# A change to a kernel

A Trainium2 kernel in Tile for eight cores. Each change is traced through the code before it is run; then its result is given, and at the end why.

## The inputs

From the reference program:

~~~python
kernel_name = 'mk_adj_resnorm_d2_adj_r2_654072'
~~~

The reference program's inputs, by name, type and shape, before any split over the cores:

~~~text
x: bfloat16 [64, 128, 64]
adj: bfloat16 [64, 128, 128]
L0_gnn_W1: bfloat16 [150, 64]
L0_gnn_b1: bfloat16 [64]
L0_gnn_W2: bfloat16 [64, 64]
L0_gnn_b2: bfloat16 [64]
L1_gnn_weight: bfloat16 [4, 1, 64, 64]
L1_gnn_bias: bfloat16 [1, 1, 64]
~~~

## The kernel

This version passes the check below. Parts that the changes do not touch are left out, as marked.

~~~python
import numpy as np
import ml_dtypes
from concourse import bass, mybir
F32 = mybir.dt.float32
BF = mybir.dt.bfloat16
F16 = mybir.dt.float16
ACT = mybir.ActivationFunctionType
ALU = mybir.AluOpType
AX = mybir.AxisListType
LN2 = float(np.log(2.0))
G = 8
THR = (-1.0, 8.0, 12.0, 16.0, 24.0, 32.0, 1.0e9)
def input_shard_spec():
    c = ("core_a", "core_b", "hbm")
    return {"x": (c, None, None), "adj": (c, None, None)}
def _bf(a):
    return np.asarray(a, np.float32).astype(ml_dtypes.bfloat16)
def _consts():
    ident = np.eye(128, dtype=np.float32)
    i64 = np.zeros((128, 64), np.float32)
    i64[np.arange(128), np.arange(128) % 64] = 1
    tri = (np.arange(128)[:, None] < np.arange(128)[None, :]).astype(np.float32)
    ones = np.ones((128, 128), np.float32)
# ... lines 24 to 40 left out
    carg = carg.reshape(64, 2560)
    cb = _bf(np.concatenate([ident, i64, tri, ones, row0], 1))
    selg = np.zeros((128, 1024), np.float16)
    for g in range(8):
        selg[g, g * 128:(g + 1) * 128] = 1
    iota = np.tile(np.arange(512, dtype=np.float16), (128, 1))
    ch = np.concatenate([np.eye(128, dtype=np.float16), iota, selg], 1)
    cf = np.zeros((128, 184), np.float32)
    k = np.arange(150, dtype=np.float64)
    e0 = np.exp(-0.1 * k * k)
# ... lines 51 to 61 left out
class _Own:
    def __init__(self, pool, suffix):
        self.pool, self.suffix = pool, suffix
    def tile(self, shape, dtype, name):
        return self.pool.tile(shape, dtype, name=name + self.suffix)
def kernel(tc, ins, outs):
    nc = tc.nc
    V, S, P, T, D = nc.vector, nc.scalar, nc.gpsimd, nc.tensor, nc.sync
# ... lines 70 to 72 left out
    ch_d = nc.inline_tensor(chn, name="ch_tab")
    cf_d = nc.inline_tensor(cfn, name="cf_tab")
    with (
        tc.sbuf_pool(name="cst", bufs=1) as cst,
        tc.sbuf_pool(name="wk", bufs=1) as wk,
        tc.sbuf_pool(name="rot", bufs=3) as rot,
# ... lines 79 to 83 left out
    ):
        bank = (bk0, bk1, bk2, bk3)
        fl = lambda t: t.rearrange("p a f -> p (a f)")
        mm = lambda o, l, r, st: T.matmul(o, lhsT=l, rhs=r, start=st, stop=False, skip_group_check=True)
        A = wk.tile([128, G, 128], BF, name="A")
        ld = lambda e, a, b: e.dma_start(out=A[:, a:b, :], in_=ins["adj"][a:b].rearrange("g n m -> n g m"))
        CB = cst.tile([128, cbn.shape[1]], BF, name="CB")
        CA = cst.tile([128, 20, 128], BF, name="CA")
        CF = cst.tile([128, cfn.shape[1]], F32, name="CF")
        CH = cst.tile([128, chn.shape[1]], F16, name="CH")
# ... lines 94 to 96 left out
        D.dma_start(out=CB[:, 0:128], in_=cb_d[:, 0:128])
# ... lines 98 to 100 left out
        D.dma_start(out=CF[:, 32:88], in_=cf_d[:, 32:88])
        D.dma_start(out=CB[:, 192:448], in_=cb_d[:, 192:448])
        D.dma_start(out=CH[:, 128:640], in_=ch_d[:, 128:640])
        lca(D, 16, 20)
        D.dma_start(out=CF[:, 0:32], in_=cf_d[:, 0:32])
        D.dma_start(out=CF[:, 88:184], in_=cf_d[:, 88:184])
        DS = wk.tile([128, 7, 128], BF, name="DS")
        WZ = wk.tile([128, 384], BF, name="WZ")
# ... lines 109 to 112 left out
        warm = pbig.tile([128, 2, 512], F32, name="warm", tag="big")
        for i in range(10):
            T.matmul(warm[:, i % 2, 0:384], lhsT=WZ[:, 0:128], rhs=WZ[:], start=True, stop=True)
        FI = wk.tile([128, 7, 8], BF, name="FI")
        c8 = wk.tile([128, 8], BF, name="c8")
        V.memset(c8[:], 8.0)
        W1b = cst.tile([128, 2, 128], BF, name="W1b")
        P.memset(W1b[:], 0.0)
        ident = CB[:, 0:128]
        I64 = CB[:, 128:192]
        tri = CB[:, 192:320]
        ones = CB[:, 320:448]
        row0 = CB[:, 448:576]
        ident16 = CH[:, 0:128]
        iota16 = CH[:, 128:640]
        selg = lambda g: CH[0:8, 640 + 128 * g:768 + 128 * g]
        sq = [wk.tile([128, 16], F32, name=f"sq{c}") for c in range(7)]
        TS = [wk.tile([128, 128], BF, name=f"TS{c}") for c in range(7)]
        pTs = [None] * 7
        def clamp(out, src, E=V):
            E.tensor_scalar(out=out, in0=src, scalar1=-4.0, scalar2=19.0, op0=ALU.max, op1=ALU.min)
        def square(c, E=V):
            d = DS[:, c, 32:48]
            E.tensor_tensor(out=sq[c][:], in0=d, in1=d, op=ALU.mult)
            E.tensor_tensor(out=DS[:, c, 0:16], in0=d, in1=d, op=ALU.mult)
        def low(c, E=V):
            E.tensor_tensor(out=DS[:, c, 16:32], in0=sq[c][:], in1=DS[:, c, 0:16], op=ALU.subtract)
        def turn(c):
            pTs[c] = bank[(0, 1, 2, 3, 1, 2, 3)[c]].tile([128, 128], BF, name=f"pT{c}", tag="b")
            T.transpose(out=pTs[c][:], in_=DS[:, c, :], identity=ident)
        def store(c):
            V.tensor_copy(out=TS[c][:], in_=pTs[c][:])
        top8 = wk.tile([128, G, 8], BF, name="top8")
        A8 = wk.tile([128, G, 128], BF, name="A8")
# ... lines 147 to 150 left out
        NB = 7
        width = [512] * 6 + [384]
        EA = wk.tile([128, NB, 4, 512], BF, name="EA")
        EB = wk.tile([128, NB, 512], BF, name="EB")
        held = {}
        def arg(c, j):
            pa = held[c, j] = pbig.tile([128, 2, 512], F32, name="pa", tag="big")
            for i in range(width[c] // 128):
                for h in range(2):
                    T.matmul(pa[:, h, 128 * i:128 * i + 128], lhsT=CA[:, 4 * (2 * j + h) + i, :], rhs=TS[c][:],
                             start=True, stop=True, skip_group_check=True)
        def ex(c, j):
            n = width[c]
            S.activation(out=EA[:, c, 2 * j:2 * j + 2, 0:n], in_=held[c, j][:, :, 0:n], func=ACT.Exp)
        def arg_tail(cs):
            pb = held[cs] = pbig.tile([128, 2, 512], F32, name="pb", tag="big")
            for u, c in enumerate(cs):
                for i in range(width[c] // 128):
                    T.matmul(pb[:, u, 128 * i:128 * i + 128], lhsT=CA[:, 16 + i, :], rhs=TS[c][:],
                             start=True, stop=True, skip_group_check=True)
        def ex_tail(cs):
            n = max(width[c] for c in cs)
            S.activation(out=EB[:, cs[0]:cs[-1] + 1, 0:n], in_=held[cs][:, 0:len(cs), 0:n], func=ACT.Exp)
        D.dma_start(out=CH[:, 0:128], in_=ch_d[:, 0:128])
        D.dma_start(out=CH[0:8, 640:1664], in_=ch_d[0:8, 640:1664])
        D.dma_start(out=CB[:, 128:192], in_=cb_d[:, 128:192])
        D.dma_start(out=CB[:, 448:], in_=cb_d[:, 448:])
        W1a = cst.tile([128, 64], BF, name="W1a")
        D.dma_start(out=W1a[:], in_=ins["L0_gnn_W1"][0:128, :])
        W1c = cst.tile([22, 64], BF, name="W1c")
        D.dma_start(out=W1c[:], in_=ins["L0_gnn_W1"][128:150, :])
        for q in range(4):
            D.dma_start(out=W1b[32 * q:32 * q + 22, q // 2, 64 * (q % 2):64 * (q % 2) + 64], in_=ins["L0_gnn_W1"][128:150, :])
        b1 = cst.tile([128, 1], BF, name="b1")
        b2 = cst.tile([128, 1], BF, name="b2")
        W2 = cst.tile([128, 64], BF, name="W2")
        WL = cst.tile([128, 4, 64], BF, name="WL")
# ... lines 188 to 191 left out
        b2r = cst.tile([1, 64], BF, name="b2r")
        D.dma_start(out=b2r[:], in_=ins["L0_gnn_b2"][:].rearrange("(o f) -> o f", o=1))
        X = wk.tile([128, G, 64], BF, name="X")
        D.dma_start(out=X[:], in_=ins["x"][:, :, :].rearrange("g n c -> n g c"))
        for h in (0, 64):
            D.dma_start(out=WL[h:h + 64, :, :], in_=ins["L1_gnn_weight"][:, 0, :, :].rearrange("k c o -> c k o"))
        bL = cst.tile([1, 64], BF, name="bL")
        D.dma_start(out=bL[:], in_=ins["L1_gnn_bias"][0, :, :])
        def hidden(c):
            n = width[c]
            pH = held["h", c] = pbig.tile([128, 2, 512], F32, name="pH", tag="big")
            for j in range(2):
                for h in range(2):
                    T.matmul(pH[64 * h:64 * h + 64, j, 0:n], lhsT=W1a[:], rhs=EA[:, c, 2 * j + h, 0:n], start=True, stop=False)
            for j in range(2):
                T.matmul(pH[:, j, 0:n], lhsT=W1b[64 * j:64 * j + 64, j, :], rhs=EB[64 * j:64 * j + 64, c, 0:n], start=False, stop=True)
        def hidden_act(c):
            n = width[c]
            h1 = held["h1", c] = wk.tile([128, 2, 512], BF, name=f"h1_{c}")
            S.activation(out=h1[:, :, 0:n], in_=held["h", c][:, :, 0:n], func=ACT.Softplus, bias=b1f[:])
        def feat(c):
            n = width[c]
            pG = held["g", c] = pbig.tile([128, 2, 512], F32, name="pG", tag="big")
            for j in range(2):
                for h in range(2):
                    T.matmul(pG[64 * j:64 * j + 64, h, 0:n], lhsT=W2[64 * h:64 * h + 64, :], rhs=held["h1", c][64 * h:64 * h + 64, j, 0:n],
                             start=True, stop=True)
        def feat_act(c):
            n = width[c]
            w2 = held["w", c] = wk.tile([128, 2, 512], BF, name=f"w2_{c}")
            S.activation(out=w2[:, :, 0:n], in_=held["g", c][:, :, 0:n], func=ACT.Softplus, bias=b2f[:])
        with tc.manual_schedule(engines={mybir.EngineType.Activation, mybir.EngineType.PE, mybir.EngineType.DVE, mybir.EngineType.Pool}):
            junk = rot.tile([128, 128], BF, name="junk")
            junkv = wk.tile([128, 16, 128], BF, name="junkv")
            deg = wk.tile([128, G], F32, name="deg")
            for g in range(4):
                S.activation(out=junk[:], in_=A[:, g, :], func=ACT.Sign, accum_out=deg[:, g:g + 1])
            cnt = lambda g: V.tensor_scalar(out=junkv[:, g, :], in0=A[:, g, :], scalar1=0.0, scalar2=None, op0=ALU.is_gt, op1=ALU.add,
                                            accum_out=deg[:, g:g + 1])
            sdeg = wk.tile([128, G], F32, name="sdeg")
# ... lines 232 to 251 left out
            dF = wk.tile([128, 6, 8], BF, name="dF")
# ... lines 253 to 257 left out
            pP = bk0.tile([128, 6, 8], F32, name="pP", tag="b")
# ... lines 259 to 265 left out
            dP = wk.tile([128, 6, 8], F32, name="dP")
            V.tensor_tensor(out=dP[:], in0=pP[:], in1=dF[:], op=ALU.mult)
            tot(0), tot(1)
            pos = wk.tile([128, 8], F32, name="pos")
# ... lines 270 to 274 left out
            PG = wk.tile([128, G, 512], BF, name="PG")
            pA = bk0.tile([128, 4, 128], F32, name="pA", tag="b")
            def onehot(g):
                (P if g in (6, 7) else V).tensor_scalar(out=PG[:, g, :], in0=iota16, scalar1=pos[:, g:g + 1], scalar2=None, op0=ALU.is_equal)
            def gather(g):
                for b in range(4):
                    mm(pA[:, b, :], PG[:, g, 128 * b:128 * b + 128], A8[:, g, :], g == 0 and b == 0)
# ... lines 282 to 284 left out
            gather(0)
            onehot(2), mr(3), onehot(3), store(3)
            arg_tail((0, 1))
            ex_tail((0, 1))
            gather(1), gather(2)
            mr(4), onehot(4), mr(5), onehot(5)
            arg(2, 0)
            ex(2, 0)
            gather(3), gather(4)
            mr(6), mr(7)
            pos16 = wk.tile([128, 8], F16, name="pos16")
            V.tensor_copy(out=pos16[:], in_=pos[:])
            arg(2, 1)
            ex(2, 1)
            gather(5), gather(6), gather(7)
            pp = bk2.tile([8, 128], F16, name="pp", tag="b")
# ... lines 301 to 303 left out
            over = wk.tile([128, 7, 8], BF, name="over")
            under = wk.tile([128, G, 128], BF, name="under")
            V.memset(over[:, 6, :], 0.0)
            V.tensor_scalar(out=under[:], in0=A[:], scalar1=0.0, scalar2=None, op0=ALU.is_lt, op1=ALU.add, accum_out=over[:, 6, 0:1])
            W1af = cst.tile([128, 64], F32, name="W1af")
            P.tensor_copy(out=W1af[:], in_=W1a[:])
            W1cf = cst.tile([22, 64], F32, name="W1cf")
            P.tensor_copy(out=W1cf[:], in_=W1c[:])
            W2f = cst.tile([64, 2, 64], F32, name="W2f")
            P.tensor_copy(out=W2f[:], in_=W2[0:64, :].unsqueeze(1).to_broadcast([64, 2, 64]))
            b1f = cst.tile([128, 1], F32, name="b1f")
            P.tensor_copy(out=b1f[:], in_=b1[:])
            onesf = cst.tile([64, 128], F32, name="onesf")
            P.memset(onesf[:], 1.0)
            b2p = cst.tile([1, 64], F32, name="b2p")
            P.tensor_copy(out=b2p[:], in_=b2r[:])
            WD = cst.tile([128, 4, 128], BF, name="WD")
            P.memset(WD[:], 0.0)
            bLr = cst.tile([128, 2, 64], BF, name="bLr")
            P.memset(bLr[:], 0.0)
            sd1 = wk.tile([128, G], F32, name="sd1")
            V.tensor_scalar(out=sd1[:], in0=sdeg[:], scalar1=1e-37, scalar2=None, op0=ALU.max)
            gt0 = wk.tile([128, G], F32, name="gt0")
            V.tensor_scalar(out=gt0[:], in0=sdeg[:], scalar1=0.0, scalar2=-1.0, op0=ALU.is_gt, op1=ALU.mult)
            dpw = wk.tile([128, G], F32, name="dpw")
            P.tensor_tensor(out=dpw[:], in0=sd1[:], in1=CF[:, 9:17], op=ALU.pow)
            ndinv = wk.tile([128, G], F32, name="ndinv")
            P.tensor_tensor(out=ndinv[:], in0=dpw[:], in1=gt0[:], op=ALU.mult)
            Sd = wk.tile([128, G, 64], F32, name="Sd")
            dinv = wk.tile([128, G], F32, name="dinv")
            Bn = wk.tile([128, G, 128], BF, name="Bn")
            for h in range(2):
                P.tensor_tensor(out=Bn[:, 4 * h:4 * h + 4, :], in0=A[:, 4 * h:4 * h + 4, :],
                                in1=ndinv[:, 4 * h:4 * h + 4].unsqueeze(2).to_broadcast([128, 4, 128]), op=ALU.mult)
            ez = wk.tile([128, G], F32, name="ez")
            V.tensor_scalar(out=ez[:], in0=sdeg[:], scalar1=0.0, scalar2=-1.0, op0=ALU.is_equal, op1=ALU.mult)
            V.tensor_scalar(out=ez[:], in0=ez[:], scalar1=1.0, scalar2=None, op0=ALU.add)
            dg = wk.tile([128, G, 128], BF, name="dg")
            P.tensor_tensor(out=dg[:], in0=ident.unsqueeze(1).to_broadcast([128, 8, 128]),
                            in1=ez[:].unsqueeze(2).to_broadcast([128, 8, 128]), op=ALU.mult)
            P.memset(Sd[:], 1.0 - 128.0 * LN2)
            arg(3, 0)
            ex(3, 0)
# ... lines 347 to 350 left out
            rk = wk.tile([128, 4, 8], BF, name="rk")
            for b in range(4):
                V.max(out=rk[:, b, :], in_=pA[:, b, :])
            deep = wk.tile([128, 6, 8], BF, name="deep")
            Aw = wk.tile([128, 128], BF, name="Aw")
# ... lines 356 to 371 left out
            posT = wk.tile([8, 128], F16, name="posT")
            V.tensor_copy(out=posT[:], in_=pp[:])
            keepwarm = bk0.tile([128, 384], F32, name="keepwarm", tag="b")
            def hot(n):
                for _ in range(n):
                    T.matmul(keepwarm[:], lhsT=WZ[:, 0:128], rhs=WZ[:], start=True, stop=True)
# ... lines 378 to 387 left out
            V.tensor_scalar(out=dinv[:], in0=ndinv[:], scalar1=-1.0, scalar2=None, op0=ALU.mult)
            LT = wk.tile([128, G, 128], BF, name="LT")
            Ln = wk.tile([128, G, 128], BF, name="Ln")
            L2 = wk.tile([128, G, 128], BF, name="L2")
            L3 = wk.tile([128, G, 128], BF, name="L3")
            half = lambda h: range(4 * h, 4 * h + 4)
            def flip(h, src, name):
                pB = held[name, h] = bank[h].tile([128, 4, 128], BF, name=f"{name}{h}", tag="b")
                for j, g in enumerate(half(h)):
                    T.transpose(out=pB[:, j, :], in_=src[:, g, :], identity=ident)
            def lap(h):
                for j, g in enumerate(half(h)):
                    V.scalar_tensor_tensor(out=LT[:, g, :], in0=held["pB", h][:, j, :], scalar=dinv[:, g:g + 1],
                                           in1=dg[:, g, :], op0=ALU.mult, op1=ALU.add)
            def power(h, src):
                p2 = held["p2", h] = bank[h].tile([128, 4, 128], F32, name=f"p2{h}", tag="b")
                for j, g in enumerate(half(h)):
                    T.matmul(p2[:, j, :], lhsT=Ln[:, g, :], rhs=src[:, g, :], start=True, stop=True, skip_group_check=True)
            def keep(h, dst, name):
                V.tensor_copy(out=dst[:, 4 * h:4 * h + 4, :], in_=held[name, h][:])
            nxt(2)
            V.tensor_scalar(out=over[:, 5, :], in0=deg[:], scalar1=64.0, scalar2=None, op0=ALU.is_gt)
            cw = wk.tile([128, 5, 8], F32, name="cw")
# ... lines 411 to 417 left out
            arg_tail((4, 5))
            hot(3)
# ... lines 420 to 422 left out
            z0 = wk.tile([64, 1], F32, name="z0")
            b2f = cst.tile([128, 1], F32, name="b2f")
            for a in range(2):
                clamp(dv[64 * a:64 * a + 64, :, 0], deep[0:64, 1, 4 * a:4 * a + 4])
            nxt(3), deal(0)
            drop(3), deal(1)
            nxt(4)
            drop(4), deal(2)
            nxt(5), deal(3)
            posb = wk.tile([128, 1024], F16, name="posb")
            def spread(h):
                pq = bk3.tile([128, 512], F32, name="pq", tag="b")
                for g in range(4):
                    T.matmul(pq[:, 128 * g:128 * g + 128], lhsT=selg(4 * h + g), rhs=posT[:], start=True, stop=True)
                V.tensor_copy(out=posb[:, 512 * h:512 * h + 512], in_=pq[:])
            TSd = wk.tile([128, 128], BF, name="TSd")
            DSd = wk.tile([128, 128], BF, name="DSd")
            EAd = wk.tile([128, 5, 512], BF, name="EAd")
            sqd = wk.tile([128, 16], F32, name="sqd")
            P.memset(DSd[:], 0.0)
            P.memset(DSd[:, 48:51], 1.0)
            def dense(i0):
                one = lambda name: bk2.tile([128, 512], F32, name=name, tag="b")
                for c in range(4):
                    clamp(DSd[:, 32:48].rearrange("p (j g k) -> p g j k", j=2, g=2),
                          A[:, 2 * c:2 * c + 2, bass.ds(i0, 8)].rearrange("p g (j k) -> p g j k", j=2))
                    d = DSd[:, 32:48]
                    V.tensor_tensor(out=sqd[:], in0=d, in1=d, op=ALU.mult)
                    V.tensor_tensor(out=DSd[:, 0:16], in0=d, in1=d, op=ALU.mult)
                    V.tensor_tensor(out=DSd[:, 16:32], in0=sqd[:], in1=DSd[:, 0:16], op=ALU.subtract)
                    pt = bk2.tile([128, 128], BF, name="ptd", tag="b")
                    T.transpose(out=pt[:], in_=DSd[:], identity=ident)
                    V.tensor_copy(out=TSd[:], in_=pt[:])
                    for q in range(5):
                        pa = one("pad")
                        for i in range(4):
                            T.matmul(pa[:, 128 * i:128 * i + 128], lhsT=CA[:, 4 * q + i, :], rhs=TSd[:], start=True, stop=True, skip_group_check=True)
                        S.activation(out=EAd[:, q, :], in_=pa[:], func=ACT.Exp)
                    hd = rot.tile([128, 2, 512], BF, name="hd")
                    for j in range(2):
                        ph = one("phd")
                        for h in range(2):
                            T.matmul(ph[64 * h:64 * h + 64, :], lhsT=W1a[:], rhs=EAd[:, 2 * j + h, :], start=True, stop=False)
                        T.matmul(ph[:], lhsT=W1b[64 * j:64 * j + 64, j, :], rhs=EAd[64 * j:64 * j + 64, 4, :], start=False, stop=True)
                        S.activation(out=hd[:, j, :], in_=ph[:], func=ACT.Softplus, bias=b1f[:])
                    wd = rot.tile([128, 2, 512], BF, name="wd")
                    for h in range(2):
                        pg = one("pgd")
                        for j in range(2):
                            T.matmul(pg[64 * j:64 * j + 64, :], lhsT=W2[64 * h:64 * h + 64, :], rhs=hd[64 * h:64 * h + 64, j, :], start=True, stop=True)
                        S.activation(out=wd[:, h, :], in_=pg[:], func=ACT.Softplus, bias=b2f[:])
                    ac = bk2.tile([128, 2, 64], F32, name="acd", tag="b")
                    for k in range(4):
                        for h in range(2):
                            mm(ac[:, h, :], wd[:, h, 128 * k:128 * k + 128], I64, k == 0 and h == 0)
                    V.tensor_tensor(out=Sd[:, 2 * c:2 * c + 2, :], in0=Sd[:, 2 * c:2 * c + 2, :], in1=ac[:], op=ALU.add)
            square(6), low(6)
            turn(6)
            store(6)
            arg(6, 0)
            ex(6, 0)
            spread(0)
            arg(6, 1)
            ex(6, 1)
            arg_tail((6,))
            pf = bk2.tile([128, 57], F32, name="pf", tag="b")
            mm(pf[:, 56:57], fl(W2f[:]), CF[0:64, 2:3], True)
            mm(pf[:, 0:56], ones, fl(over[:]), False)
            ex_tail((6,))
            V.tensor_tensor(out=b2f[:], in0=pf[:, 56:57], in1=b2[:], op=ALU.add)
            pfs = wk.tile([128, 1], F32, name="pfs")
            V.tensor_reduce(out=pfs[:], in_=pf[:, 0:56], axis=AX.X, op=ALU.add)
            flag = wk.tile([128, 1], mybir.dt.int32, name="flag")
            V.tensor_scalar(out=flag[:], in0=pfs[:], scalar1=0.5, scalar2=None, op0=ALU.is_gt)
            nf = wk.tile([128, 1], F32, name="nf")
            V.tensor_scalar(out=nf[:], in0=pfs[:], scalar1=0.5, scalar2=None, op0=ALU.is_lt)
            I64n = wk.tile([128, 64], BF, name="I64n")
            V.tensor_scalar(out=I64n[:], in0=I64, scalar1=nf[:], scalar2=None, op0=ALU.mult)
            spread(1)
            PT = wk.tile([128, 4, 1024], BF, name="PT")
            def spot(b, E=V):
                E.tensor_scalar(out=PT[:, b, :], in0=posb[:], scalar1=CF[:, 5 + b:6 + b], scalar2=None, op0=ALU.is_equal)
            flip(0, Bn, "pB")
            lap(0)
            flip(1, Bn, "pB")
            p0 = bk3.tile([64, 1], F32, name="p0", tag="b")
            T.matmul(p0[:], lhsT=W1af[:], rhs=CF[:, 0:1], start=True, stop=False)
            T.matmul(p0[:], lhsT=W1cf[:], rhs=CF[0:22, 1:2], start=False, stop=True)
            ET = mybir.EngineType
            run = nc.values_load(flag[0:1, 0:1], engines=[ET.Activation, ET.PE, ET.DVE, ET.Pool, ET.SP], min_val=0, max_val=1)
            with tc.If(run > 0):
                with tc.For_i(0, 128, 8) as i0:
                    dense(i0)
            hidden(4)
            hidden_act(4)
            hidden(5)
            hidden_act(5)
            S.activation(out=z0[:], in_=p0[:], func=ACT.Softplus, bias=b1f[0:64, :])
            lap(1)
            flip(0, LT, "pN")
            keep(0, Ln, "pN")
            feat(4)
            feat_act(4)
            z0b = wk.tile([64, 128], F32, name="z0b")
            V.tensor_scalar(out=z0b[:], in0=onesf[:], scalar1=z0[:], scalar2=-LN2, op0=ALU.mult, op1=ALU.add)
            flip(1, LT, "pN")
            keep(1, Ln, "pN")
            hidden(6)
            hidden_act(6)
            p1 = bk3.tile([128, 64], F32, name="p1", tag="b")
            T.matmul(p1[:], lhsT=z0b[:], rhs=W2f[:, 0, :], start=True, stop=False)
            T.matmul(p1[:], lhsT=onesf[0:1, :], rhs=b2p[:], start=False, stop=True)
            power(0, LT)
            keep(0, L2, "p2")
            feat(5)
            feat_act(5)
            f0 = wk.tile([128, 64], F32, name="f0")
            S.activation(out=f0[:], in_=p1[:], func=ACT.Softplus)
            power(1, LT)
            keep(1, L2, "p2")
            spot(0), spot(1), spot(2), spot(3, P)
            WC = cst.tile([128, 4, 64], BF, name="WC")
            P.tensor_tensor(out=WC[:, 0, :], in0=WL[:, 0, :], in1=WL[:, 2, :], op=ALU.subtract)
            w3t = cst.tile([128, 64], F32, name="w3t")
# ... lines 547 to 553 left out
            ce = wk.tile([128, 8], F32, name="ce")
# ... lines 555 to 558 left out
            EE = wk.tile([128, G, 64], F32, name="EE")
            V.tensor_tensor(out=EE[:], in0=ce[:].unsqueeze(2).to_broadcast([128, 8, 64]),
                            in1=f0[:].unsqueeze(1).to_broadcast([128, 8, 64]), op=ALU.mult)
            Eh = wk.tile([128, G, 64], BF, name="Eh")
            V.tensor_tensor(out=EE[:], in0=EE[:], in1=Sd[:], op=ALU.add)
            V.tensor_copy(out=Eh[:], in_=EE[:])
            El = wk.tile([128, G, 64], BF, name="El")
            V.tensor_tensor(out=El[:], in0=EE[:], in1=Eh[:], op=ALU.subtract)
            accC = bk3.tile([128, 4, 64], F32, name="accC", tag="b")
            hidden(0)
            hidden_act(0)
# ... lines 570 to 573 left out
            feat(6)
            feat_act(6)
# ... lines 576 to 580 left out
            hidden(1)
            hidden_act(1)
            power(0, L2)
            keep(0, L3, "p2")
# ... lines 585 to 587 left out
            for j in range(2):
                for a in range(2):
                    mm(accC[0:64, 0, :], w6[:, j, 64 * a:64 * a + 64], I64, False)
                for a in range(8):
                    mm(accC[0:32, 0, :], w6[:, j, 128 + 32 * a:160 + 32 * a], I64, False)
            power(1, L2)
            sC = wk.tile([128, 4, 64], BF, name="sC")
            V.tensor_scalar(out=sC[:], in0=accC[:], scalar1=nf[:], scalar2=None, op0=ALU.mult)
            keep(1, L3, "p2")
            mine = wk.tile([128, G, 64], BF, name="mine")
            class Pair:
                def __init__(self, c):
                    self.c = c
                    self.gs = slice(2 * c, 2 * c + 2)
                    self.own = _Own(wk, f"_{c}")
                def first(self):
                    c = self.c
                    self.acc = bank[c].tile([128, 2, 64], F32, name="acc", tag="b")
                    for j in range(2):
                        for b in range(4):
                            g = 2 * c + j
                            mm(self.acc[:, j, :], PT[:, b, 128 * g:128 * g + 128], sC[:, b, :], j == 0 and b == 0)
                    for e in (Eh, El):
                        mm(fl(self.acc[:]), ident, fl(e[:, self.gs, :]), False)
                def red(self):
                    for k in range(4):
                        for j in range(2):
                            mm(self.acc[:, j, :], held["w", self.c][:, j, 128 * k:128 * k + 128], I64n[:], False)
                def stats(self, src, which):
                    st = self.own.tile([128, 2, 6], F32, name=f"st{which}")
                    mv = self.own.tile([128, 2, 2], F32, name=f"mv{which}")
                    ve = self.own.tile([128, 2], F32, name=f"ve{which}")
                    rs = self.own.tile([128, 2], F32, name=f"rs{which}")
                    for j in range(2):
                        V.bn_stats(out=st[:, j, :], in_=src[:, j, :])
                    for j in range(2):
                        V.bn_aggr(out=mv[:, j, :], in_=st[:, j, :])
                    V.tensor_scalar(out=ve[:], in0=mv[:, :, 1], scalar1=1e-5, scalar2=None, op0=ALU.add)
                    P.tensor_tensor(out=rs[:], in0=ve[:], in1=CF[:, 17:19], op=ALU.pow)
                    self.mv, self.rs = mv, rs
                def prod(self):
                    self.xp = self.own.tile([128, 2, 64], F32, name="xp")
                    V.tensor_tensor(out=self.xp[:], in0=self.acc[:], in1=X[:, self.gs, :], op=ALU.mult)
                def norm1(self):
                    self.x1b = self.own.tile([128, 2, 64], BF, name="x1b")
                    for j in range(2):
                        V.tensor_scalar(out=self.x1b[:, j, :], in0=self.xp[:, j, :], scalar1=self.mv[:, j, 0:1],
                                        scalar2=self.rs[:, j:j + 1], op0=ALU.subtract, op1=ALU.mult)
                    self.pX = bank[self.c].tile([128, 128], BF, name="pX", tag="b")
                    T.transpose(out=self.pX[:], in_=fl(self.x1b[:]), identity=ident)
                def xT_(self):
                    self.xT = self.own.tile([128, 128], BF, name="xT")
                    V.tensor_copy(out=self.xT[:], in_=self.pX[:])
                    if self.c >= 2:
                        pZ = pbig.tile([128, 2, 512], F32, name="pZ", tag="big")
                        self.pU, self.po = pZ[:, 0, 0:384], pZ[:, 1, 0:128]
                    else:
                        self.pU = bank[self.c].tile([128, 384], F32, name="pU", tag="b")[:]
                    T.matmul(self.pU, lhsT=self.xT[:], rhs=fl(WD[:, 1:4, :]), start=True, stop=True, skip_group_check=True)
                def ucopy(self):
                    self.U = self.own.tile([128, 3, 2, 64], BF, name="U")
                    Uf = self.U[:].rearrange("p k j f -> p (k j f)")
                    if self.c >= 2:
                        S.activation(out=Uf, in_=self.pU, func=ACT.Identity)
                    else:
                        V.tensor_copy(out=Uf, in_=self.pU)
                def cheb(self):
                    if self.c < 2:
                        self.po = bank[self.c].tile([128, 128], F32, name="po", tag="b")[:]
                    mm(self.po, self.xT[:], WD[:, 0, :], True)
                    mm(self.po, row0, fl(bLr[:]), False)
                    mm(self.po, ident, fl(self.x1b[:]), False)
                    for kk, Lk in enumerate((LT, L2, L3)):
                        for j in range(2):
                            mm(self.po[:, 64 * j:64 * j + 64], Lk[:, 2 * self.c + j, :], self.U[:, kk, j, :], False)
                    self.pv = self.po.rearrange("p (j f) -> p j f", j=2)
                def out_stats(self):
                    self.stats(self.pv, 1)
                def norm2(self, js=(0, 1), eng="a"):
                    if eng == "a":
                        nm = self.own.tile([128, 2], F32, name="nm")
                        V.scalar_tensor_tensor(out=nm[:], in0=self.mv[:, :, 0], scalar=-1.0, in1=self.rs[:], op0=ALU.mult, op1=ALU.mult)
                    for j in js:
                        o = mine[:, 2 * self.c + j, :]
                        if eng == "a":
                            S.activation(out=o, in_=self.pv[:, j, :], func=ACT.Identity, scale=self.rs[:, j:j + 1], bias=nm[:, j:j + 1])
                        else:
                            V.tensor_scalar(out=o, in0=self.pv[:, j, :], scalar1=self.mv[:, j, 0:1], scalar2=self.rs[:, j:j + 1],
                                            op0=ALU.subtract, op1=ALU.mult)
            p = [Pair(c) for c in range(4)]
            s1 = lambda q: (q.prod(), q.stats(q.xp, 0))
            hidden(2)
            hidden_act(2)
            p[0].first()
            feat(1)
            feat_act(1)
            p[0].red()
            s1(p[0])
            hidden(3)
            hidden_act(3)
            p[1].first(), p[2].first(), p[3].first()
            p[0].norm1()
            feat(2)
            feat_act(2)
            p[1].red()
            p[0].xT_()
            s1(p[1])
            feat(3)
            feat_act(3)
            p[0].ucopy()
# ... lines 698 to 723 left out
        recv = [wk.tile([128, 8, 64 * (b - a)], BF, name=f"every{a}") for a, b in parts]
# ... lines 725 to 735 left out
~~~

## The check

Each version is built for the chip and then run in the instruction-level simulator with its race detector on. The run must end, and the outputs must be finite and agree with the reference within bounds. A version can fail by a data race, a semaphore race, a deadlock, NaN or inf, wrong values, a read of memory that it has not written, or a refusal by the build. The simulator fills memory that was never written with NaN and refuses most reads of bytes that still belong to an earlier tile. Tile gives a tile its slot at its first write; tiles of one tag take their slots in the order in which the code first writes them, while other ready work may be reordered; a deadlock over slots is found when the kernel is built. The race detector takes semaphore waits and drains, with what follows from them, as order. Queue order serves between TensorE's matmuls and transposes, except in the row-tile case below; on another engine it does not order a compute instruction's write after an earlier compute instruction's read, whatever the distance. It also counts as data races, when nothing orders them, two engines on one PSUM bank and 32-partition quadrant, reads included; two matmuls from different row tiles of one tiling mode into one bank and quadrant; and two Pool instructions in which different Q7 cores both read or both write the same 16 partitions, the cores being counted from each operand's start partition. A wait on an engine's compute instruction covers its earlier compute instructions. Most reads of SBUF or PSUM bytes last written under another tensor's name are refused, padding included.

## Change 1, to the kernel above

~~~diff
--- before.py
+++ after.py
@@ -40,11 +40,8 @@
                 carg[48:51, blk, col] = quad[:, ks]
     carg = carg.reshape(64, 2560)
     cb = _bf(np.concatenate([ident, i64, tri, ones, row0], 1))
-    selg = np.zeros((128, 1024), np.float16)
-    for g in range(8):
-        selg[g, g * 128:(g + 1) * 128] = 1
     iota = np.tile(np.arange(512, dtype=np.float16), (128, 1))
-    ch = np.concatenate([np.eye(128, dtype=np.float16), iota, selg], 1)
+    ch = np.concatenate([np.eye(128, dtype=np.float16), iota], 1)
     cf = np.zeros((128, 184), np.float32)
     k = np.arange(150, dtype=np.float64)
     e0 = np.exp(-0.1 * k * k)
@@ -72,6 +69,7 @@
     ca_d = nc.inline_tensor(can, name="ca_tab")
     ch_d = nc.inline_tensor(chn, name="ch_tab")
     cf_d = nc.inline_tensor(cfn, name="cf_tab")
+    pos_d = nc.dram_tensor("pos_d", [8, 128], F16)
     with (
         tc.sbuf_pool(name="cst", bufs=1) as cst,
         tc.sbuf_pool(name="wk", bufs=1) as wk,
@@ -125,7 +123,6 @@
         row0 = CB[:, 448:576]
         ident16 = CH[:, 0:128]
         iota16 = CH[:, 128:640]
-        selg = lambda g: CH[0:8, 640 + 128 * g:768 + 128 * g]
         sq = [wk.tile([128, 16], F32, name=f"sq{c}") for c in range(7)]
         TS = [wk.tile([128, 128], BF, name=f"TS{c}") for c in range(7)]
         pTs = [None] * 7
@@ -172,7 +169,6 @@
             n = max(width[c] for c in cs)
             S.activation(out=EB[:, cs[0]:cs[-1] + 1, 0:n], in_=held[cs][:, 0:len(cs), 0:n], func=ACT.Exp)
         D.dma_start(out=CH[:, 0:128], in_=ch_d[:, 0:128])
-        D.dma_start(out=CH[0:8, 640:1664], in_=ch_d[0:8, 640:1664])
         D.dma_start(out=CB[:, 128:192], in_=cb_d[:, 128:192])
         D.dma_start(out=CB[:, 448:], in_=cb_d[:, 448:])
         W1a = cst.tile([128, 64], BF, name="W1a")
@@ -226,6 +222,9 @@
             deg = wk.tile([128, G], F32, name="deg")
             for g in range(4):
                 S.activation(out=junk[:], in_=A[:, g, :], func=ACT.Sign, accum_out=deg[:, g:g + 1])
+            under = wk.tile([128, G, 128], BF, name="under")
+            below = wk.tile([128, 1], F32, name="below")
+            S.activation(out=under[:], in_=A[:], func=ACT.Relu, scale=-1.0, accum_out=below[:])
             cnt = lambda g: V.tensor_scalar(out=junkv[:, g, :], in0=A[:, g, :], scalar1=0.0, scalar2=None, op0=ALU.is_gt, op1=ALU.add,
                                             accum_out=deg[:, g:g + 1])
             sdeg = wk.tile([128, G], F32, name="sdeg")
@@ -282,29 +281,43 @@
             onehot(6), onehot(7)
             onehot(0), onehot(1), store(2)
             turn(3)
+            arg_tail((0, 1))
+            ex_tail((0, 1))
             gather(0)
             onehot(2), mr(3), onehot(3), store(3)
-            arg_tail((0, 1))
-            ex_tail((0, 1))
+            arg(2, 0)
+            ex(2, 0)
             gather(1), gather(2)
             mr(4), onehot(4), mr(5), onehot(5)
-            arg(2, 0)
-            ex(2, 0)
-            gather(3), gather(4)
+            arg(2, 1)
+            ex(2, 1)
             mr(6), mr(7)
+            gather(3), gather(6)
+            arg(3, 0)
+            ex(3, 0)
+            gather(4), gather(5), gather(7)
             pos16 = wk.tile([128, 8], F16, name="pos16")
             V.tensor_copy(out=pos16[:], in_=pos[:])
-            arg(2, 1)
-            ex(2, 1)
-            gather(5), gather(6), gather(7)
             pp = bk2.tile([8, 128], F16, name="pp", tag="b")
             T.transpose(out=pp[:], in_=pos16[:], identity=ident16)
             for g in range(2, G):
                 tot(g)
-            over = wk.tile([128, 7, 8], BF, name="over")
-            under = wk.tile([128, G, 128], BF, name="under")
-            V.memset(over[:, 6, :], 0.0)
-            V.tensor_scalar(out=under[:], in0=A[:], scalar1=0.0, scalar2=None, op0=ALU.is_lt, op1=ALU.add, accum_out=over[:, 6, 0:1])
+            over = wk.tile([128, 8, 8], BF, name="over")
+            V.memset(over[:, 7, :], 0.0)
+            sd1 = wk.tile([128, G], F32, name="sd1")
+            V.tensor_scalar(out=sd1[:], in0=sdeg[:], scalar1=1e-37, scalar2=None, op0=ALU.max)
+            gt0 = wk.tile([128, G], F32, name="gt0")
+            V.tensor_scalar(out=gt0[:], in0=sdeg[:], scalar1=0.0, scalar2=-1.0, op0=ALU.is_gt, op1=ALU.mult)
+            dpw = wk.tile([128, G], F32, name="dpw")
+            P.tensor_tensor(out=dpw[:], in0=sd1[:], in1=CF[:, 9:17], op=ALU.pow)
+            ndinv = wk.tile([128, G], F32, name="ndinv")
+            P.tensor_tensor(out=ndinv[:], in0=dpw[:], in1=gt0[:], op=ALU.mult)
+            Sd = wk.tile([128, G, 64], F32, name="Sd")
+            dinv = wk.tile([128, G], F32, name="dinv")
+            Bn = wk.tile([128, G, 128], BF, name="Bn")
+            for h in range(2):
+                P.tensor_tensor(out=Bn[:, 4 * h:4 * h + 4, :], in0=A[:, 4 * h:4 * h + 4, :],
+                                in1=ndinv[:, 4 * h:4 * h + 4].unsqueeze(2).to_broadcast([128, 4, 128]), op=ALU.mult)
             W1af = cst.tile([128, 64], F32, name="W1af")
             P.tensor_copy(out=W1af[:], in_=W1a[:])
             W1cf = cst.tile([22, 64], F32, name="W1cf")
@@ -321,29 +334,7 @@
             P.memset(WD[:], 0.0)
             bLr = cst.tile([128, 2, 64], BF, name="bLr")
             P.memset(bLr[:], 0.0)
-            sd1 = wk.tile([128, G], F32, name="sd1")
-            V.tensor_scalar(out=sd1[:], in0=sdeg[:], scalar1=1e-37, scalar2=None, op0=ALU.max)
-            gt0 = wk.tile([128, G], F32, name="gt0")
-            V.tensor_scalar(out=gt0[:], in0=sdeg[:], scalar1=0.0, scalar2=-1.0, op0=ALU.is_gt, op1=ALU.mult)
-            dpw = wk.tile([128, G], F32, name="dpw")
-            P.tensor_tensor(out=dpw[:], in0=sd1[:], in1=CF[:, 9:17], op=ALU.pow)
-            ndinv = wk.tile([128, G], F32, name="ndinv")
-            P.tensor_tensor(out=ndinv[:], in0=dpw[:], in1=gt0[:], op=ALU.mult)
-            Sd = wk.tile([128, G, 64], F32, name="Sd")
-            dinv = wk.tile([128, G], F32, name="dinv")
-            Bn = wk.tile([128, G, 128], BF, name="Bn")
-            for h in range(2):
-                P.tensor_tensor(out=Bn[:, 4 * h:4 * h + 4, :], in0=A[:, 4 * h:4 * h + 4, :],
-                                in1=ndinv[:, 4 * h:4 * h + 4].unsqueeze(2).to_broadcast([128, 4, 128]), op=ALU.mult)
-            ez = wk.tile([128, G], F32, name="ez")
-            V.tensor_scalar(out=ez[:], in0=sdeg[:], scalar1=0.0, scalar2=-1.0, op0=ALU.is_equal, op1=ALU.mult)
-            V.tensor_scalar(out=ez[:], in0=ez[:], scalar1=1.0, scalar2=None, op0=ALU.add)
-            dg = wk.tile([128, G, 128], BF, name="dg")
-            P.tensor_tensor(out=dg[:], in0=ident.unsqueeze(1).to_broadcast([128, 8, 128]),
-                            in1=ez[:].unsqueeze(2).to_broadcast([128, 8, 128]), op=ALU.mult)
             P.memset(Sd[:], 1.0 - 128.0 * LN2)
-            arg(3, 0)
-            ex(3, 0)
             arg(3, 1)
             ex(3, 1)
             arg_tail((2, 3))
@@ -371,6 +362,9 @@
             low(5)
             posT = wk.tile([8, 128], F16, name="posT")
             V.tensor_copy(out=posT[:], in_=pp[:])
+            D.dma_start(out=pos_d[:, :], in_=posT[:])
+            posb = wk.tile([128, 1024], F16, name="posb")
+            D.dma_start(out=posb[:], in_=pos_d[:, :].rearrange("g p -> (g p)").partition_broadcast(128))
             keepwarm = bk0.tile([128, 384], F32, name="keepwarm", tag="b")
             def hot(n):
                 for _ in range(n):
@@ -385,7 +379,6 @@
             hot(2)
             ex(5, 0)
             drop(1)
-            V.tensor_scalar(out=dinv[:], in0=ndinv[:], scalar1=-1.0, scalar2=None, op0=ALU.mult)
             LT = wk.tile([128, G, 128], BF, name="LT")
             Ln = wk.tile([128, G, 128], BF, name="Ln")
             L2 = wk.tile([128, G, 128], BF, name="L2")
@@ -398,7 +391,7 @@
             def lap(h):
                 for j, g in enumerate(half(h)):
                     V.scalar_tensor_tensor(out=LT[:, g, :], in0=held["pB", h][:, j, :], scalar=dinv[:, g:g + 1],
-                                           in1=dg[:, g, :], op0=ALU.mult, op1=ALU.add)
+                                           in1=ident, op0=ALU.mult, op1=ALU.add)
             def power(h, src):
                 p2 = held["p2", h] = bank[h].tile([128, 4, 128], F32, name=f"p2{h}", tag="b")
                 for j, g in enumerate(half(h)):
@@ -406,6 +399,8 @@
             def keep(h, dst, name):
                 V.tensor_copy(out=dst[:, 4 * h:4 * h + 4, :], in_=held[name, h][:])
             nxt(2)
+            V.tensor_scalar(out=over[:, 6, :], in0=sdeg[:], scalar1=0.0, scalar2=None, op0=ALU.is_le)
+            V.tensor_scalar(out=over[:, 7, 0:1], in0=below[:], scalar1=0.0, scalar2=None, op0=ALU.is_gt)
             V.tensor_scalar(out=over[:, 5, :], in0=deg[:], scalar1=64.0, scalar2=None, op0=ALU.is_gt)
             cw = wk.tile([128, 5, 8], F32, name="cw")
             V.tensor_tensor(out=cw[:], in0=pos[:].unsqueeze(1).to_broadcast([128, 5, 8]),
@@ -415,8 +410,10 @@
             arg(5, 1)
             hot(2)
             ex(5, 1)
+            flip(0, Bn, "pB")
             arg_tail((4, 5))
-            hot(3)
+            flip(1, Bn, "pB")
+            hot(1)
             ex_tail((4, 5))
             dv = DS[:, 6, 32:48].rearrange("p (q i) -> p q i", i=4)
             deal = lambda a: clamp(dv[32 * a:32 * a + 32, :, 1:3], deep[0:32, 2 + a, :].rearrange("p (q i) -> p q i", i=2))
@@ -424,23 +421,17 @@
             b2f = cst.tile([128, 1], F32, name="b2f")
             for a in range(2):
                 clamp(dv[64 * a:64 * a + 64, :, 0], deep[0:64, 1, 4 * a:4 * a + 4])
-            nxt(3), deal(0)
-            drop(3), deal(1)
-            nxt(4)
-            drop(4), deal(2)
-            nxt(5), deal(3)
-            posb = wk.tile([128, 1024], F16, name="posb")
-            def spread(h):
-                pq = bk3.tile([128, 512], F32, name="pq", tag="b")
-                for g in range(4):
-                    T.matmul(pq[:, 128 * g:128 * g + 128], lhsT=selg(4 * h + g), rhs=posT[:], start=True, stop=True)
-                V.tensor_copy(out=posb[:, 512 * h:512 * h + 512], in_=pq[:])
             TSd = wk.tile([128, 128], BF, name="TSd")
             DSd = wk.tile([128, 128], BF, name="DSd")
             EAd = wk.tile([128, 5, 512], BF, name="EAd")
             sqd = wk.tile([128, 16], F32, name="sqd")
             P.memset(DSd[:], 0.0)
             P.memset(DSd[:, 48:51], 1.0)
+            def isolate():
+                ez = wk.tile([128, G], F32, name="ez")
+                V.tensor_scalar(out=ez[:], in0=sdeg[:], scalar1=0.0, scalar2=-1.0, op0=ALU.is_equal, op1=ALU.mult)
+                for g in range(G):
+                    V.scalar_tensor_tensor(out=LT[:, g, :], in0=ident, scalar=ez[:, g:g + 1], in1=LT[:, g, :], op0=ALU.mult, op1=ALU.add)
             def dense(i0):
                 one = lambda name: bk2.tile([128, 512], F32, name=name, tag="b")
                 for c in range(4):
@@ -476,71 +467,44 @@
                         for h in range(2):
                             mm(ac[:, h, :], wd[:, h, 128 * k:128 * k + 128], I64, k == 0 and h == 0)
                     V.tensor_tensor(out=Sd[:, 2 * c:2 * c + 2, :], in0=Sd[:, 2 * c:2 * c + 2, :], in1=ac[:], op=ALU.add)
+            nxt(3), deal(0)
+            drop(3), deal(1)
+            nxt(4)
+            drop(4), deal(2)
+            nxt(5), deal(3)
             square(6), low(6)
             turn(6)
+            V.tensor_scalar(out=dinv[:], in0=ndinv[:], scalar1=-1.0, scalar2=None, op0=ALU.mult)
             store(6)
             arg(6, 0)
             ex(6, 0)
-            spread(0)
+            pf = bk2.tile([128, 65], F32, name="pf", tag="b")
+            mm(pf[:, 64:65], fl(W2f[:]), CF[0:64, 2:3], True)
+            mm(pf[:, 0:64], ones, fl(over[:]), False)
+            pfs = wk.tile([128, 1], F32, name="pfs")
+            flag = wk.tile([128, 1], mybir.dt.int32, name="flag")
+            nf = wk.tile([128, 1], F32, name="nf")
+            I64n = wk.tile([128, 64], BF, name="I64n")
+            lap(0)
             arg(6, 1)
             ex(6, 1)
-            arg_tail((6,))
-            pf = bk2.tile([128, 57], F32, name="pf", tag="b")
-            mm(pf[:, 56:57], fl(W2f[:]), CF[0:64, 2:3], True)
-            mm(pf[:, 0:56], ones, fl(over[:]), False)
-            ex_tail((6,))
-            V.tensor_tensor(out=b2f[:], in0=pf[:, 56:57], in1=b2[:], op=ALU.add)
-            pfs = wk.tile([128, 1], F32, name="pfs")
-            V.tensor_reduce(out=pfs[:], in_=pf[:, 0:56], axis=AX.X, op=ALU.add)
-            flag = wk.tile([128, 1], mybir.dt.int32, name="flag")
+            V.tensor_reduce(out=pfs[:], in_=pf[:, 0:64], axis=AX.X, op=ALU.add)
             V.tensor_scalar(out=flag[:], in0=pfs[:], scalar1=0.5, scalar2=None, op0=ALU.is_gt)
-            nf = wk.tile([128, 1], F32, name="nf")
+            V.tensor_tensor(out=b2f[:], in0=pf[:, 64:65], in1=b2[:], op=ALU.add)
             V.tensor_scalar(out=nf[:], in0=pfs[:], scalar1=0.5, scalar2=None, op0=ALU.is_lt)
-            I64n = wk.tile([128, 64], BF, name="I64n")
             V.tensor_scalar(out=I64n[:], in0=I64, scalar1=nf[:], scalar2=None, op0=ALU.mult)
-            spread(1)
+            lap(1)
             PT = wk.tile([128, 4, 1024], BF, name="PT")
             def spot(b, E=V):
                 E.tensor_scalar(out=PT[:, b, :], in0=posb[:], scalar1=CF[:, 5 + b:6 + b], scalar2=None, op0=ALU.is_equal)
-            flip(0, Bn, "pB")
-            lap(0)
-            flip(1, Bn, "pB")
+            arg_tail((6,))
+            ex_tail((6,))
             p0 = bk3.tile([64, 1], F32, name="p0", tag="b")
             T.matmul(p0[:], lhsT=W1af[:], rhs=CF[:, 0:1], start=True, stop=False)
             T.matmul(p0[:], lhsT=W1cf[:], rhs=CF[0:22, 1:2], start=False, stop=True)
-            ET = mybir.EngineType
-            run = nc.values_load(flag[0:1, 0:1], engines=[ET.Activation, ET.PE, ET.DVE, ET.Pool, ET.SP], min_val=0, max_val=1)
-            with tc.If(run > 0):
-                with tc.For_i(0, 128, 8) as i0:
-                    dense(i0)
-            hidden(4)
-            hidden_act(4)
-            hidden(5)
-            hidden_act(5)
-            S.activation(out=z0[:], in_=p0[:], func=ACT.Softplus, bias=b1f[0:64, :])
-            lap(1)
-            flip(0, LT, "pN")
-            keep(0, Ln, "pN")
-            feat(4)
-            feat_act(4)
-            z0b = wk.tile([64, 128], F32, name="z0b")
-            V.tensor_scalar(out=z0b[:], in0=onesf[:], scalar1=z0[:], scalar2=-LN2, op0=ALU.mult, op1=ALU.add)
-            flip(1, LT, "pN")
-            keep(1, Ln, "pN")
-            hidden(6)
-            hidden_act(6)
-            p1 = bk3.tile([128, 64], F32, name="p1", tag="b")
-            T.matmul(p1[:], lhsT=z0b[:], rhs=W2f[:, 0, :], start=True, stop=False)
-            T.matmul(p1[:], lhsT=onesf[0:1, :], rhs=b2p[:], start=False, stop=True)
-            power(0, LT)
-            keep(0, L2, "p2")
-            feat(5)
-            feat_act(5)
-            f0 = wk.tile([128, 64], F32, name="f0")
-            S.activation(out=f0[:], in_=p1[:], func=ACT.Softplus)
-            power(1, LT)
-            keep(1, L2, "p2")
-            spot(0), spot(1), spot(2), spot(3, P)
+            rewarm = bk2.tile([128, 384], F32, name="rewarm", tag="b")
+            for _ in range(3):
+                T.matmul(rewarm[:], lhsT=WZ[:, 0:128], rhs=WZ[:], start=True, stop=True)
             WC = cst.tile([128, 4, 64], BF, name="WC")
             P.tensor_tensor(out=WC[:, 0, :], in0=WL[:, 0, :], in1=WL[:, 2, :], op=ALU.subtract)
             w3t = cst.tile([128, 64], F32, name="w3t")
@@ -551,6 +515,45 @@
             for h in (0, 64):
                 P.tensor_copy(out=WD[h:h + 64, :, h:h + 64], in_=WC[h:h + 64, :, :])
             P.tensor_copy(out=bLr[0:1], in_=bL[:].unsqueeze(1).to_broadcast([1, 2, 64]))
+            spot(0, P), spot(1, P), spot(2, P), spot(3, P)
+            ET = mybir.EngineType
+            run = nc.values_load(flag[0:1, 0:1], engines=[ET.Activation, ET.PE, ET.DVE, ET.Pool, ET.SP], min_val=0, max_val=1)
+            with tc.If(run > 0):
+                isolate()
+                with tc.For_i(0, 128, 8) as i0:
+                    dense(i0)
+            hidden(4)
+            hidden_act(4)
+            flip(0, LT, "pN")
+            flip(1, LT, "pN")
+            keep(0, Ln, "pN")
+            keep(1, Ln, "pN")
+            hidden(5)
+            hidden_act(5)
+            power(0, LT)
+            S.activation(out=z0[:], in_=p0[:], func=ACT.Softplus, bias=b1f[0:64, :])
+            keep(0, L2, "p2")
+            feat(4)
+            feat_act(4)
+            power(1, LT)
+            keep(1, L2, "p2")
+            z0b = wk.tile([64, 128], F32, name="z0b")
+            V.tensor_scalar(out=z0b[:], in0=onesf[:], scalar1=z0[:], scalar2=-LN2, op0=ALU.mult, op1=ALU.add)
+            hidden(6)
+            hidden_act(6)
+            power(0, L2)
+            keep(0, L3, "p2")
+            feat(5)
+            feat_act(5)
+            p1 = bk3.tile([128, 64], F32, name="p1", tag="b")
+            T.matmul(p1[:], lhsT=z0b[:], rhs=W2f[:, 0, :], start=True, stop=False)
+            T.matmul(p1[:], lhsT=onesf[0:1, :], rhs=b2p[:], start=False, stop=True)
+            hidden(0)
+            hidden_act(0)
+            power(1, L2)
+            keep(1, L3, "p2")
+            f0 = wk.tile([128, 64], F32, name="f0")
+            S.activation(out=f0[:], in_=p1[:], func=ACT.Softplus)
             ce = wk.tile([128, 8], F32, name="ce")
             V.tensor_tensor(out=cw[:], in0=cw[:], in1=CF[:, 104:144].rearrange("p (t g) -> p t g", t=5), op=ALU.mult)
             V.tensor_reduce(out=ce[:], in_=cw[:].rearrange("p t g -> p g t"), axis=AX.X, op=ALU.add)
@@ -564,36 +567,33 @@
             V.tensor_copy(out=Eh[:], in_=EE[:])
             El = wk.tile([128, G, 64], BF, name="El")
             V.tensor_tensor(out=El[:], in0=EE[:], in1=Eh[:], op=ALU.subtract)
+            feat(6)
+            feat_act(6)
             accC = bk3.tile([128, 4, 64], F32, name="accC", tag="b")
-            hidden(0)
-            hidden_act(0)
             w4 = held["w", 4]
             for k in range(4):
                 for j in range(2):
                     mm(accC[:, j:4:2, :], w4[:, j, 128 * k:128 * k + 128], ident, k == 0 and j == 0)
-            feat(6)
-            feat_act(6)
+            hidden(1)
+            hidden_act(1)
             w5 = held["w", 5]
             for k in range(4):
                 mm(accC[:, 0, :], w5[:, 0, 128 * k:128 * k + 128], I64, False)
             for k in range(4):
                 mm(fl(accC[:, 0:2, :]), w5[:, 1, 128 * k:128 * k + 128], ident, False)
-            hidden(1)
-            hidden_act(1)
-            power(0, L2)
-            keep(0, L3, "p2")
             feat(0)
             feat_act(0)
             w6 = held["w", 6]
+            hidden(2)
+            hidden_act(2)
             for j in range(2):
                 for a in range(2):
                     mm(accC[0:64, 0, :], w6[:, j, 64 * a:64 * a + 64], I64, False)
+            for j in range(2):
                 for a in range(8):
                     mm(accC[0:32, 0, :], w6[:, j, 128 + 32 * a:160 + 32 * a], I64, False)
-            power(1, L2)
             sC = wk.tile([128, 4, 64], BF, name="sC")
             V.tensor_scalar(out=sC[:], in0=accC[:], scalar1=nf[:], scalar2=None, op0=ALU.mult)
-            keep(1, L3, "p2")
             mine = wk.tile([128, G, 64], BF, name="mine")
             class Pair:
                 def __init__(self, c):
@@ -676,24 +676,23 @@
                                             op0=ALU.subtract, op1=ALU.mult)
             p = [Pair(c) for c in range(4)]
             s1 = lambda q: (q.prod(), q.stats(q.xp, 0))
-            hidden(2)
-            hidden_act(2)
-            p[0].first()
             feat(1)
             feat_act(1)
+            hidden(3)
+            hidden_act(3)
+            p[0].first()
             p[0].red()
             s1(p[0])
-            hidden(3)
-            hidden_act(3)
-            p[1].first(), p[2].first(), p[3].first()
-            p[0].norm1()
             feat(2)
             feat_act(2)
+            p[1].first()
             p[1].red()
-            p[0].xT_()
-            s1(p[1])
             feat(3)
             feat_act(3)
+            p[2].first(), p[3].first()
+            p[0].norm1()
+            s1(p[1])
+            p[0].xT_()
             p[0].ucopy()
             p[0].cheb()
             p[1].norm1()
~~~

### Trace

1. The diff, in order.
   - `_consts`: `selg` leaves `ch`, so CH narrows from 1664 to 640 columns.
   - A DRAM tensor `pos_d` [8,128] F16 is added; the lambda `selg` and its load go.
   - An ACT Relu over A writes `under` and accumulates `below`.
   - `arg_tail((0, 1))`, `arg(2, *)`, `arg(3, 0)` and the gathers are reordered (pool pbig, and pA in bk0).
   - `over` grows to [128,8,8]; its check for negatives moves to column 7, and column 6 takes `sdeg <= 0`.
   - The degree chain moves up; `dg` goes and `lap` takes `ident`.
   - `posT` goes to `pos_d` and is broadcast back to `posb`; `spread` (bk3) goes.
   - `flip(0, Bn, "pB")` (bk0) and `flip(1, Bn, "pB")` (bk1) move up around `arg_tail((4, 5))`; `hot(3)` becomes `hot(1)` after both (keepwarm, bk0).
   - `isolate` is added and runs inside the If.
   - `pf` grows to 65 columns, both laps move ahead of the If, and `rewarm` is added in bk2.
   - The hidden/feat/power/keep sequence and the pair sequence are reordered.

2. Constants. Are any removed columns still read? `ident16 = CH[:, 0:128]` and `iota16 = CH[:, 128:640]` end at 640, which is the new width. The two remaining loads are 0:128 and 128:640. `selg` was read only in `spread`, which goes with it. `_consts` is partly left out, but these ranges agree.

3. The Relu. `S.activation(out=under[:], in_=A[:], func=ACT.Relu, scale=-1.0, accum_out=below[:])` gives max(-A, 0), so a positive sum means a negative entry. Is `below` written before its read? `over[:, 7, 0:1]` is computed from it much later, and Tile's tracked dependency covers ACT to DVE. The memset `over[:, 7, :]` fills the other seven columns. Column 6 is written whole from sdeg. Columns 0 to 4 are written, if anywhere, in lines left out. The operands are SBUF, legal for both engines. This closes.

4. Gathers. The start flag is set only for `g == 0 and b == 0`, and gather(0) still comes first among the gathers. After it the order is 1, 2, 3, 6, 4, 5, 7. The Trainium skill's PSUM page says a matmul without first_mm overwrites where the bit is clear and adds where it is set, so columns b = 1 to 3 overwrite on group 0 and add afterwards. mr(6) precedes gather(6); onehot(6) and onehot(7) were issued earlier. The sum does not depend on the order of g. This closes.

5. `arg_tail((0, 1))` moved above gather(0) needs TS[0] and TS[1]. Their store lines are in the part left out, and store(2) is printed above the moved call. `arg(2, 0)` comes after store(2), and `arg(3, 0)` after store(3). Each pbig tile is emptied by the ex printed right after it, so slots turn over in order.

6. The DRAM round trip. `D.dma_start(out=pos_d[:, :], in_=posT[:])` is followed by a read of the same bytes on the same queue. Queue order would not make that safe; a completion wait is needed. Tile records read-after-write on accessed tensors, and both accesses name `pos_d` directly, so a wait is expected. No printed line proves that tracking reaches this raw DRAM tensor. Flat index g*128+p matches the 1024 columns that `spread` used to fill. This remains a small doubt.

7. bk0 around the flips. The users of tag "b" in bk0, by first write, are pT0, pP, pA, keepwarm, then pB0. keepwarm is made once, by `keepwarm = bk0.tile([128, 384], F32, name="keepwarm", tag="b")`, and every `hot(n)` writes that same tile: `T.matmul(keepwarm[:], ...)`. The old order of the printed calls was hot(2), hot(2), hot(3), and only much later `flip(0, Bn, "pB")`. The last use of keepwarm came before the first write of pB0.

   The new order on PE is: `hot(2)`, `flip(0, Bn, "pB")`, matmuls of `arg_tail((4, 5))`, `flip(1, Bn, "pB")`, `hot(1)`.

   Question: can pB0 get its slot at flip(0)? Its first write is the transpose for g = 0 into `bank[0].tile([128, 4, 128], BF, ...)`. With one slot, that slot belongs to keepwarm until keepwarm is released, and a tile's release depends on all its accessors. The last accessor is the matmul in `hot(1)`. So the transpose waits for `hot(1)`.

   Can `hot(1)` run first? It is a PE instruction written after flip(0), and the code lies inside `tc.manual_schedule(engines={..., mybir.EngineType.PE, ...})`, so PE keeps the written order. `hot(1)` stands behind the transpose that waits for it. That is a cycle on one engine.

8. How many slots has bk0? The pool lines are left out, so the count follows from banks. PSUM has 8 banks of 2 KiB per partition. bk0 to bk3 need at least one each, 4 in all. A pbig tile [128,2,512] F32 is 4 KiB, two banks. Two pbig slots take the other 4 banks, for a total of 8. A second bk0 slot would leave 3 banks for pbig, which is one slot, and that would serialise all the arg/ex work. The code's pattern of alternating hidden/feat against activations, and its spreading of the pT tiles over banks `(0, 1, 2, 3, 1, 2, 3)`, fits two pbig slots and one in each bank pool. The count is inferred, not printed.

   A different slot order does not help: pB0 would need keepwarm's slot in any case. flip(1) uses bk1 and has no such overlap with keepwarm. The first cycle is therefore at flip(0).

9. The remaining places. `lap(0)` follows the dinv write and reads pB0; `lap(1)` reads pB1, and both fill LT. `isolate` takes ez = -1 where sdeg is 0 and adds ident*ez, removing the diagonal as `dg` did; the flag is raised in that case through `over[:, 6, :]`. pf uses 65 columns of one bank; start is set on column 64, and the second matmul overwrites columns 0 to 63 whose bits are clear. `rewarm` follows pf in bk2; pf's reads by the reduce and the b2f add are earlier in program order. p0, p1 and accC follow each other in bk3, with the reads of p0 and p1 before the next first write. power(0, L2) reads L2 kept just before it. The keeps in bk0 and bk1 alternate with each write and fit one slot.

10. Weighing. The cycle between flip(0) and `hot(1)` through bk0's slot is independent of timing and is met while the kernel is being built. The `pos_d` ordering is only a possibility and would show later. The forecast is a deadlock over the slot of bk0, with the inferred single slot as the main uncertainty.

Verdict before the run: it deadlocks (chance of passing: 9 in 100).

### Result

The version deadlocked.

~~~text
concourse.bass_interp.DeadlockException: Deadlock detected!
Tile pB0_569 (needed by I-570, InstMatmult from kernel.py::390) is waiting for a slot of tag 'b' of pool 'b0' (bufs=1); all of that tag's slots are held by keepwarm_515.
If the tiles on a line above must be live at the same time, raise bufs= for their tag or give some of them another tag.
Core 0, ins I-571, InstMatmult from kernel.py::390 deadlocked waiting for instruction I-570, InstMatmult from kernel.py::390 to start in instruction I-571
Core 0, ins I-572, InstMatmult from kernel.py::390 deadlocked waiting for instruction I-570, InstMatmult from kernel.py::390 to start in instruction I-572
Core 0, ins I-575, InstMatmult from kernel.py::166 deadlocked waiting for instruction I-573, InstMatmult from kernel.py::390 to start in instruction I-575
Core 0, ins I-576, InstMatmult from kernel.py::166 deadlocked waiting for instruction I-575, InstMatmult from kernel.py::166 to start in instruction I-576
Core 0, ins I-577, InstMatmult from kernel.py::166 deadlocked waiting for instruction I-575, InstMatmult from kernel.py::166 to start in instruction I-577
Core 0, ins I-577, InstMatmult from kernel.py::166 deadlocked waiting for instruction I-576, InstMatmult from kernels/tile_own_c
~~~

## Trying a fix

Step 7 found this fault. Its pB0 is pB0_569, whose first transpose is I-570; keepwarm_515 holds the only slot of pool b0, bufs=1. A repair must place every `hot` ahead of `flip(0, Bn, "pB")`. The message is cut within the I-577 line.

~~~diff
--- before.py
+++ after.py
@@ -411,8 +411,8 @@
             hot(2)
             ex(5, 1)
+            hot(1)
             flip(0, Bn, "pB")
             arg_tail((4, 5))
             flip(1, Bn, "pB")
-            hot(1)
             ex_tail((4, 5))
             dv = DS[:, 6, 32:48].rearrange("p (q i) -> p q i", i=4)
~~~

With `hot(1)` first, no printed use of `keepwarm` follows pB0's first write, so bk0's slot passes on in PE order. The patch adds no tile. The later users of bk0 are each read by a copy or product before the next first write. The remaining risk is what the deadlock hid: the order of the two accesses to `pos_d`, left-out users of bk1 to bk3, and the long reordering of hidden, feat and pairs. None shows a cycle in the printed lines. Chance of passing: 77 in 100.

The patched version passed the check.

The pass confirms that moving `hot(1)` ahead of `flip(0, Bn, "pB")` clears the cycle, though the patched version was not run on a chip. The fault is cured; the one warm-up matmul of `hot(1)` is kept and now stands ahead of both flips. "A repair must place every `hot` ahead" is too strong: a separate warm-up tile, likely in bk2 as `rewarm` is, would also do, and so would a second slot if PSUM had a bank for it, which the bank count inferred in step 8 leaves open only at the cost of pbig. The `pos_d` order was not tested alone.

## Why change 1 failed

The deciding rule is Tile's: a slot passes to the next tile only after the last access to the tile that holds it, while `tc.manual_schedule` keeps the listed engines in written order. Before the change the three printed `hot` calls, `hot(3)` included, stood well before `flip(0, Bn, "pB")`, so keepwarm had no use left when pB0 was first written.

On a chip. The build stops while the instructions are being ordered, so no program exists and nothing reaches a chip.

The trace in hindsight. The forecast was right; step 7 decided it. The buffer count of bk0 that step 8 inferred from banks is now printed in the message. Step 1 says that both laps move ahead of the If, but `lap(0)` already stood ahead of it; only `lap(1)` crosses it. The doubt of step 6 about `pos_d` concerns lines that the patched version keeps, and it passed the check.

To carry over. When a first write of a tile moves up on an engine kept in written order, look for later uses of the tiles that hold the slots of its tag, warm-up matmuls included. If no slot can come free without a use that stands behind that first write on the same engine, or that otherwise waits for it, the build deadlocks.
